# A change to a kernel

A Trainium2 kernel in raw Bass. Each change is traced through the code before it is run; then its result is given, and at the end why.

## The inputs

From the reference program:

~~~python
kernel_name = 'mk_gnn_preln_d2_gnn_r8_5d7da8'
~~~

The reference program's inputs, by name, type and shape:

~~~text
x: float32 [6250, 512]
src: int32 [100000]
dst: int32 [100000]
edge_attr_4: float32 [100000, 4]
edge_attr_8: float32 [100000, 8]
L0_gnn_W0: float32 [512, 512]
L0_gnn_b0: float32 [512]
L0_gnn_lw0: float32 [512, 512]
L0_gnn_lb0: float32 [512]
L0_gnn_g0: float32 [512]
L0_gnn_be0: float32 [512]
L0_gnn_W1: float32 [512, 512]
L0_gnn_b1: float32 [512]
L0_gnn_lw1: float32 [512, 512]
L0_gnn_lb1: float32 [512]
L0_gnn_g1: float32 [512]
L0_gnn_be1: float32 [512]
L0_gnn_pw: float32 [512, 512]
L0_gnn_pb: float32 [512]
L1_gnn_W_up0: float32 [128, 128]
L1_gnn_W_up1: float32 [128, 128]
L1_gnn_W_mlp1: float32 [8, 64]
L1_gnn_W_mlp2: float32 [64, 64]
L1_gnn_W_mlp3: float32 [64, 64]
L1_gnn_W_mlp4: float32 [64, 512]
L1_gnn_W_out0: float32 [256, 128]
L1_gnn_W_out1: float32 [256, 128]
~~~

## The kernel

This version passes the check below. Parts that the changes do not touch are left out, as marked.

~~~python
from contextlib import ExitStack
import concourse.bass as bass
from concourse import mybir
P = 128
N, D, E = 6250, 512, 100000
NW = (N + P - 1) // P
NPAD = NW * P
TAIL = N - (NW - 1) * P
NT = 784
NG = NT // 2
NB = 8
NK = 6
NV = 4
BT = 4
LAG = 1
NU = 4
KC = D // P
HID = 64
RB = 8
EPS = 1e-5
SILU_2MOM = 1.679177
AVG = 10.0
ALU = mybir.AluOpType
ACT = mybir.ActivationFunctionType
# ... lines 25 to 28 left out
X = mybir.AxisListType.X
def build(nc, a, out):
    with ExitStack() as ctx:
        def sb(name, shape, dt=F32):
            return ctx.enter_context(nc.sbuf_tensor(name, shape, dt))
        def sem(name):
            return ctx.enter_context(nc.semaphore(name))
        def dram(name, shape, dt=F32):
            return nc.dram_tensor(name, shape, dt).ap()
# ... lines 38 to 45 left out
        bank = [ctx.enter_context(nc.psum_tensor(f"bank{i}", [P, D], F32)) for i in range(8)]
        src_i = sb("src_i", [P, NT + BT], I32)
        dst_f = sb("dst_f", [P, NT])
        y_t = sb("y_t", [P, NT * 4])
# ... lines 50 to 65 left out
        W = {k: dense_w[:, i, :, :] for i, k in enumerate(("W0", "lw0", "W1", "lw1", "pw"))}
# ... lines 67 to 72 left out
        bia = {k: sb("v_" + k, [P, D]) for k in ("b1", "lb1", "g1", "be1", "pb")}
        ring = sb("ring", [P, NK * BT * D])
        ring_h = ring[:, :].bitcast(F16).rearrange("p (b k n) -> p b k n", b=NK, k=BT)
        for i, k in enumerate(("b0", "g0", "be0")):
            bia[k] = ring[:, 10752 + i * D:10752 + (i + 1) * D]
# ... lines 78 to 110 left out
        ohp_b = ohp[:, :, :, :].rearrange("p (b a) k n -> p b (a k) n", b=NV)
        ring_b = ring[:, :].bitcast(F16).rearrange("p (b k h n) -> p b k h n", b=NK, k=BT, h=2)
        idx_b = sb("idx", [P, NK, BT], I32)
        idx = idx_b[:, :, :].rearrange("p b (a k) -> p (b a) k", k=2)
        tw = sb("tw", [P, 2 * D], F16)
# ... lines 116 to 118 left out
        AT = sb("AT", [P, 8, P])
# ... lines 120 to 144 left out
        def s(name):
            return sem(name)
# ... lines 147 to 161 left out
        n_g, n_hi, n_tr, n_ht, n_mm, n_hl = (s("norm_affine_ready"), s("norm_table_high"), s("norm_turned"),
                                             s("norm_transposed"), s("norm_projected"), s("norm_loop_ready"))
        hl_st = [s(f"loop0_stored{i}") for i in range(2)]
        sq_ready, sq_sum, nrm_max, nrm_root = (s("squares_ready"), s("squares_summed"), s("column_norm_ready"),
                                               s("column_norm_root"))
        def peeled(eng, stages):
            depth = max(d for d, _ in stages)
            for w in range(depth + 1):
                for d, f in stages:
                    if w - d >= 0:
                        f(w - d)
            with eng.Fori(depth + 1, NW) as w:
                for d, f in stages:
                    f(w - d)
            for w in range(NW, NW + depth):
                for d, f in stages:
                    if w - d < NW:
                        f(w - d)
        def tiles(eng, stages):
            depth = max(d for d, _ in stages)
            first = depth + depth % 2 + 2
            def at(tile):
                for d, f in stages:
                    if 0 <= tile - d < NW:
                        f(tile - d, (tile - d) // 2, (tile - d) % 2)
            for tile in range(first):
                at(tile)
            with eng.Fori(first // 2, NW // 2) as j:
                for b in range(2):
                    for d, f in stages:
                        f(j * 2 + (b - d), j + (b - d) // 2, (b - d) % 2)
            for tile in range(NW - NW % 2, NW + depth):
                at(tile)
        def before(eng, sm, tile, back=2):
            if not isinstance(tile, int) or tile >= back:
                eng.wait_ge(sm, tile - (back - 1))
        def after(eng, sm, w, per=1):
            if isinstance(w, int):
                if w > 0:
                    eng.wait_ge(sm, w * per)
            else:
                eng.wait_ge(sm, w * per)
        def looped(eng, body, n):
            body(0)
            with eng.Fori(1, n) as i:
                body(i)
        def rows(t, w):
            return t[w * P:(w + 1) * P, :] if isinstance(w, int) else t[bass.ds(w * P, P), :]
        def col(t, w):
            return t[:, w:w + 1] if isinstance(w, int) else t[:, bass.ds(w, 1)]
        def window_range(eng, w):
            at = w * 2
            if isinstance(w, int):
                la, ha = rng[0:1, at:at + 1], rng[0:1, at + 1:at + 2]
            else:
                la, ha = rng[0:1, bass.ds(at, 1)], rng[0:1, bass.ds(w * 2 + 1, 1)]
            return eng.value_load(la, min_val=0, max_val=NG - 2), eng.value_load(ha, min_val=2, max_val=NG)
        def block_range(eng, w):
            if isinstance(w, int):
                la, ha = rngb[0:1, 0, w:w + 1], rngb[0:1, 1, w:w + 1]
            else:
                la, ha = rngb[0:1, 0, bass.ds(w, 1)], rngb[0:1, 1, bass.ds(w, 1)]
            return eng.value_load(la, min_val=0, max_val=NT // BT - 1), eng.value_load(ha, min_val=1, max_val=NT // BT)
        def pick(eng, sel, lo, hi, body):
            if hi - lo == 1:
                body(lo)
                return
            mid = (lo + hi) // 2
            with eng.If(sel < mid):
                pick(eng, sel, lo, mid, body)
            with eng.Else():
                pick(eng, sel, mid, hi, body)
        def over_windows(eng, window):
            window(0)
            window(1)
            with eng.Fori(2, NW - 1) as w:
                window(w)
            window(NW - 1)
        block = ctx.enter_context(nc.Block())
        def gcn_sems(L):
            names = ("used", "idx_ready", "onehot", "arrived", "sum_done", "self_in", "hl_in", "y_read",
                     "relu_done", "stats", "std", "scale")
            if L == 0:
                names += ("r_stored", "tab_stored", "hl_stored", "tn", "h1_ready", "turned", "at_ready", "dense_done",
                          "high", "tab_ready", "hl_ready")
            else:
                names += ("r0_in", "xs_ready", "xs_turned", "xT_ready", "proj_done", "x_in", "x1_ready", "x1_stored",
                          "h_ready", "h_turned", "hT_ready", "up_done", "up_ready", "up_stored")
            S = {k: s(f"gcn{L}_{k}") for k in names}
            S["got"] = [s(f"gcn{L}_gathered{k}") for k in range(NK)]
            return S
        G = [gcn_sems(0), gcn_sems(1)]
        w_bank = [[bank[2], bank[3]], [bank[7], bank[5]]]
        m_bank = [bank[4], bank[6]]
        M = {k: s("tp_" + k) for k in (
            "idx_ready", "w_done", "w13", "t2", "q0", "p2", "u_used", "w_read", "onehot", "seg_done",
            "sum_done", "mA", "mB", "turned", "mT_a", "mT_b", "o_done", "x1_in", "out_ready", "stored")}
        M["got"] = [s(f"tp_gathered{k}") for k in range(NU)]
        M["hid_in"] = [s(f"tp_hidden_in{k}") for k in range(2)]
        @block.sync
        def _(sp):
            for t, k in ((src_i[:, 0:NT], "src_t"), (dst_i, "dst_t"), (dst_g, "dst_g"), (y_t[:, :], "ea_t")):
                sp.dma_start(t, a[k]).then_inc(s_edge, 16)
            for k in bia:
                sp.dma_start(bia[k][:, :], a[k].rearrange("(a d) -> a d", a=1).broadcast_to([P, D])).then_inc(s_small, 16)
            sp.dma_start(wup[:, 0, :], a["W_up0"]).then_inc(s_small, 16)
            sp.dma_start(wup[:, 1, :], a["W_up1"]).then_inc(s_small, 16)
            sp.dma_start(wo[:, 0:2, :], a["W_out0"].rearrange("(c p) n -> p c n", p=P)).then_inc(s_small, 16)
            sp.dma_start(wo[:, 2:4, :], a["W_out1"].rearrange("(c p) n -> p c n", p=P)).then_inc(s_small, 16)
            sp.wait_ge(s_wz, 3)
            for t, k, n in ((w1, "W_mlp1", RB), (w2, "W_mlp2", HID), (w3, "W_mlp3", HID)):
                for h in range(2):
                    sp.dma_start(t[h * n:(h + 1) * n, h * HID:(h + 1) * HID], a[k]).then_inc(s_small, 16)
            for h in range(2):
                for c, f in enumerate((0, 2, 1, 3)):
                    sp.dma_start(w4[h * HID:(h + 1) * HID, c * P:(c + 1) * P],
                                 a["W_mlp4"][:, f * P:(f + 1) * P]).then_inc(s_small, 16)
            sp.wait_ge(s_gext, 1)
            sp.dma_start(ext_d.rearrange("a (p q) -> p a q", q=4), ext[:, :, :]).then_inc(s_extst, 16)
            for k in W:
                sp.dma_start(W[k][:, :, :], a[k].rearrange("(c p) n -> p c n", p=P)).then_inc(s_big, 16)
            sp.wait_ge(s_extst, 16)
            sp.dma_start(extb[:, :, :], ext_d.rearrange("(o a) g -> o a g", o=1).broadcast_to([NW, 2, NG])).then_inc(s_extld, 16)
            def load_x(tile, q, b):
                before(sp, n_h, tile)
                if isinstance(tile, int) and tile == NW - 1:
                    sp.dma_start(xin[0:TAIL, b, :], a["x"][N - TAIL:N, :]).then_inc(x_in[b], 16)
                else:
                    sp.dma_start(xin[:, b, :], rows(a["x"], tile)).then_inc(x_in[b], 16)
            def store_table(tile, q, b):
                sp.wait_ge(n_out, tile + 1)
                sp.dma_start(rows(tab_d[0], tile), tout[:, b, :]).then_inc(t_st[b], 16)
                sp.wait_ge(n_hl, tile + 1)
                sp.dma_start(rows(hl_d[0], tile), hl_out[b][:, :]).then_inc(hl_st[b], 16)
            sp.wait_ge(s_rcol, 1)
            sp.dma_start(rng_d, rcol_i[:, :]).then_inc(s_rst, 16)
            sp.wait_ge(s_rst, 16)
            sp.dma_start(rng[:, :], rng_d.rearrange("(o w) k -> o (w k)", o=1).broadcast_to([P, 2 * NW])).then_inc(s_rld, 16)
            tiles(sp, [(0, load_x), (8, store_table)])
            for b in range(2):
                sp.wait_ge(t_st[b], 16 * (NW // 2 + 1 - b))
                sp.wait_ge(hl_st[b], 16 * (NW // 2 + 1 - b))
            for L in range(2):
                S = G[L]
                def load_self(w, S=S, L=L):
                    after(sp, S["sum_done"], w)
                    sp.dma_start(tw[:, :], rows(tab_d[L], w)).then_inc(S["self_in"], 16)
                def load_hl(w, S=S, L=L):
                    after(sp, S["y_read"], w)
                    sp.dma_start(hlw[:, :], rows(hl_d[L], w)).then_inc(S["hl_in"], 16)
                def store_r(w, S=S):
                    sp.wait_ge(S["relu_done"], w + 1)
                    sp.dma_start(rows(r0_d, w), r[:, :]).then_inc(S["r_stored"], 16)
                def store_tab(w, S=S):
                    sp.wait_ge(S["tab_ready"], w + 1)
                    sp.dma_start(rows(tab_d[1], w), tout[:, 0, :]).then_inc(S["tab_stored"], 16)
                def store_hl(w, S=S):
                    sp.wait_ge(S["hl_ready"], w + 1)
                    sp.dma_start(rows(hl_d[1], w), agg[:, :]).then_inc(S["hl_stored"], 16)
                def load_r0(w, S=S):
                    after(sp, S["xs_ready"], w)
                    sp.dma_start(r0w[:, :], rows(r0_d, w)).then_inc(S["r0_in"], 16)
                def load_x(w, S=S):
                    after(sp, S["x1_ready"], w)
                    if isinstance(w, int) and w == NW - 1:
                        sp.dma_start(xw[0:TAIL, :], a["x"][N - TAIL:N, :]).then_inc(S["x_in"], 16)
                    else:
                        sp.dma_start(xw[:, :], rows(a["x"], w)).then_inc(S["x_in"], 16)
                def store_x1(w, S=S):
                    sp.wait_ge(S["x1_ready"], w + 1)
                    sp.dma_start(rows(x1_d, w), x1[:, :]).then_inc(S["x1_stored"], 16)
                def store_up(w, S=S):
                    sp.wait_ge(S["up_ready"], w + 1)
                    sp.dma_start(rows(up_d, w), uo[:, :]).then_inc(S["up_stored"], 16)
# ... lines 336 to 346 left out
            sp.reg_mov(c, 1)
            def hidden(w):
                lo, hi = window_range(sp, w)
                with sp.Fori(lo, hi) as g:
                    n = sp.snap(c)
                    def load(b):
                        sp.wait_ge(M["w_done"], n)
                        sp.reg_add(c, c, 1)
                        sp.dma_start(hid[:, b, :], hid_d[bass.ds(g, 1), :, :].rearrange("g p e -> p (g e)")).then_inc(
                            M["hid_in"][b], 16)
                    pick(sp, sp.snap(n % 2), 0, 2, load)
            def load_x1(w):
                after(sp, M["out_ready"], w)
                sp.dma_start(xw[:, :], rows(x1_d, w)).then_inc(M["x1_in"], 16)
            def store_out(w):
                sp.wait_ge(M["out_ready"], w + 1)
                if isinstance(w, int) and w == NW - 1:
                    sp.dma_start(out[N - TAIL:N, :], x1[0:TAIL, :]).then_inc(M["stored"], 16)
                else:
                    sp.dma_start(rows(out, w), x1[:, :]).then_inc(M["stored"], 16)
            peeled(sp, [(0, hidden), (2, store_out), (1, load_x1)])
            sp.wait_ge(M["stored"], 16 * NW)
        @block.gpsimd
        def _(g_):
            g_.iota(iota_i[:, :], [[1, P]], base=0, channel_multiplier=0).then_inc(s_cst, 1)
            g_.iota(pid_i[:, :], [[1, 1]], base=0, channel_multiplier=1).then_inc(s_cst, 1)
            g_.iota(asc_i[:, :], [[1, NG]], base=1, channel_multiplier=0).then_inc(s_cst, 1)
            g_.iota(wlo_i[:, :], [[1, 1]], base=0, channel_multiplier=P).then_inc(s_cst, 1)
            g_.memset(eps[:, :], EPS).then_inc(s_cst, 1)
            g_.memset(zeros[:, :], 0.0).then_inc(s_cst, 1)
            g_.memset(src_i[:, NT:], 0).then_inc(s_cst, 1)
            g_.memset(ones, 1.0).then_inc(s_cst, 1)
            g_.memset(w1[:, :], 0.0).then_inc(s_wz, 1)
            g_.memset(w2[:, :], 0.0).then_inc(s_wz, 1)
            g_.memset(w3[:, :], 0.0).then_inc(s_wz, 1)
            def affine(tile, q, b):
                g_.wait_ge(n_t, tile + 1)
                g_.tensor_tensor(tn[:, b, :], tn[:, b, :], bia["g0"][:, :], ALU.mult)
                g_.drain()
                before(g_, n_tr, tile)
                g_.tensor_tensor(t32[:, b, :], tn[:, b, :], bia["be0"][:, :], ALU.add).then_inc(n_g, 1)
            tiles(g_, [(0, affine)])
            def gathers(S, table, name, buffers, ring_v, idx_t):
                c = g_.alloc_register(f"pool_{name}_count")
                g_.reg_mov(c, 1)
                def body(w):
                    lo, hi = window_range(g_, w)
                    with g_.Fori(lo, hi) as g:
                        n = g_.snap(c)
                        g_.wait_ge(S["u_used"], n)
                        def gather(b):
                            g_.tensor_copy(idx_t[:, b, :], src_i[:, bass.ds(g * 2, 2)]).then_inc(S["idx_ready"], 1)
                            g_.wait_ge(S["idx_ready"], c)
                            g_.reg_add(c, c, 1)
                            for k in range(2):
                                g_.indirect_dma_start(ring_v[:, b, k, :], None, table,
                                                      bass.IndirectOffsetOnAxis(idx_t[:, b, k:k + 1], 0)).then_inc(S["got"][b], 16)
                        pick(g_, g_.snap(n % buffers), 0, buffers, gather)
                peeled(g_, [(0, body)])
            def gathers_ahead(S, table, name):
                c = g_.alloc_register(f"pool_{name}_count")
                g_.reg_mov(c, 1)
                d = g_.alloc_register(f"pool_{name}_copied")
                g_.reg_mov(d, 0)
                free = [g_.alloc_register(f"pool_{name}_free{b}") for b in range(NK)]
                for b in range(NK):
                    g_.reg_mov(free[b], NV)
                def body(w):
                    lo, hi = block_range(g_, w)
                    n = g_.snap(c)
                    slot, first = g_.snap(n % NK), g_.snap(lo * BT)
                    if not isinstance(w, int) or w > 0:
                        last = g_.snap(d)
                        g_.wait_ge(S["idx_ready"], last)
                    g_.reg_add(d, d, 1)
                    g_.tensor_copy(idx_b[:, bass.ds(slot, 1), :].rearrange("p b k -> p (b k)"),
                                   src_i[:, bass.ds(first, BT)]).then_inc(S["idx_ready"], 1)
                    with g_.Fori(lo, hi) as g:
                        n = g_.snap(c)
                        copied, ahead = g_.snap(d), g_.snap(g * BT + BT)
                        landed = g_.snap((n + (NK - 1 - LAG)) // NK * (16 * BT))
                        visited = g_.snap(n + w + (NV + 1))
                        def gather(b):
                            def row(k):
                                g_.indirect_dma_start(ring_h[:, b, k, :], None, table,
                                                      bass.IndirectOffsetOnAxis(idx_b[:, b, k:k + 1], 0)).then_inc(S["got"][b], 16)
                            g_.wait_ge(S["used"], free[b])
                            g_.reg_mov(free[b], visited)
                            g_.wait_ge(S["idx_ready"], copied)
                            g_.reg_add(d, d, 1)
                            row(0)
                            row(1)
                            g_.tensor_copy(idx_b[:, (b + 1) % NK, :], src_i[:, bass.ds(ahead, BT)]).then_inc(S["idx_ready"], 1)
                            row(2)
                            with g_.If(n > LAG):
                                g_.wait_ge(S["got"][(b - LAG) % NK], landed)
                                g_.nop().then_inc(S["arrived"], 1)
                            row(3)
                            g_.reg_add(c, c, 1)
                        pick(g_, g_.snap(n % NK), 0, NK, gather)
                peeled(g_, [(0, body)])
                total = g_.snap(c)
                for b in range(NK):
                    g_.wait_ge(S["got"][b], g_.snap((total + (NK - 2 - (b - 1) % NK)) // NK * (16 * BT)))
                g_.nop().then_inc(S["arrived"], LAG)
                last = g_.snap(d)
                g_.wait_ge(S["idx_ready"], last)
                g_.nop().then_inc(S["idx_ready"], 1)
            g_.wait_ge(s_edge, 64)
            g_.wait_ge(s_blocks, 1)
            for b in range(2):
                g_.wait_ge(t_st[b], 16 * (NW // 2 + 1 - b))
                g_.wait_ge(hl_st[b], 16 * (NW // 2 + 1 - b))
            gathers_ahead(G[0], tab_d[0], "gcn0")
            g_.wait_ge(G[0]["tab_stored"], 16 * NW)
            gathers_ahead(G[1], tab_d[1], "gcn1")
            g_.wait_ge(G[1]["up_stored"], 16 * NW)
            gathers(M, up_d, "tp", NU, ring_u, idx)
        @block.scalar
        def _(ac):
            ac.wait_ge(s_small, 16 * (len(bia) + 4 + 6 + 8))
            ac.mul(w1[:, :], w1[:, :], RB ** -0.5)
            for t in (w2, w3):
                ac.mul(t[:, :], t[:, :], SILU_2MOM * HID ** -0.5)
            ac.mul(w4[:, 0:3 * P], w4[:, 0:3 * P], SILU_2MOM * HID ** -0.5)
            ac.mul(w4[:, 3 * P:], w4[:, 3 * P:], SILU_2MOM * HID ** -0.5 * 3 ** -0.5)
            ac.mul(wup[:, :, :], wup[:, :, :], P ** -0.5)
            ac.mul(wo[:, :, :], wo[:, :, :], (2 * P) ** -0.5 / AVG)
            ac.drain()
            ac.nop().then_inc(s_wsc, 1)
            ac.wait_ge(s_big, 16 * len(W))
            for L, k in enumerate(("W0", "W1")):
                if L > 0:
                    ac.wait_ge(sq_sum, L)
                ac.activation(wsq[:, :, :], W[k][:, :, :], ACT.Square).then_inc(sq_ready, 1)
            ac.wait_ge(nrm_max, 1)
            ac.activation(bound[:, :, 7], bound[:, :, 7], ACT.Sqrt).then_inc(nrm_root, 1)
            ac.wait_ge(deg_ready, 1)
            ac.activation(rdeg[:, :], rdeg[:, :], ACT.Sqrt).then_inc(deg_sq, 1)
            def std1(tile, q, b):
                ac.wait_ge(n_st1, tile + 1)
                ac.activation(mv[:, b, 2:3], mv[:, b, 1:2], ACT.Sqrt, bias=eps[:, 0:1]).then_inc(n_sd1, 1)
            def relu1(tile, q, b):
                ac.wait_ge(n_rs1, tile + 1)
                before(ac, n_t, tile)
                ac.activation(hrel[:, b, :], xin[:, b, :], ACT.Relu, bias=mv[:, b, 4:5], scale=mv[:, b, 3:4]).then_inc(n_h, 1)
            def std2(tile, q, b):
                ac.wait_ge(n_st2, tile + 1)
                ac.activation(mv2[:, b, 2:3], mv2[:, b, 1:2], ACT.Sqrt, bias=eps[:, 0:1]).then_inc(n_sd2, 1)
            def scaled1(tile, q, b):
                ac.wait_ge(n_rs2, tile + 1)
                before(ac, n_g, tile)
                ac.activation(tn[:, b, :], hrel[:, b, :], ACT.Identity, bias=mv2[:, b, 4:5],
                              scale=mv2[:, b, 3:4]).then_inc(n_t, 1)
            def copy_turned(tile, q, b):
                ac.wait_ge(n_tr, tile + 1)
                before(ac, n_mm, tile)
                ac.copy(AT[:, b * 4:b * 4 + 4, :], bank[b][:, :].rearrange("p (c n) -> p c n", c=4)).then_inc(n_ht, 1)
            def table_high(tile, q, b):
                ac.wait_ge(n_mm, tile + 1)
                after(ac, t_st[b], q, 16)
                ac.mul(tout[:, b, 0:D], bank[2 + b][:, :], col(dup[:, 0, :], tile)).then_inc(n_hi, 1)
            tiles(ac, [(3, scaled1), (7, table_high), (5, copy_turned), (1, relu1), (2, std2), (0, std1)])
            ac.wait_ge(s_blocks, 1)
            for L in range(2):
                S = G[L]
                def relu_r(w, S=S, L=L):
                    ac.wait_ge(S["y_read"], w + 1)
                    if L == 0:
                        after(ac, S["r_stored"], w, 16)
                    else:
                        after(ac, S["xs_ready"], w)
                    ac.activation(r[:, :], yb[:, :], ACT.Relu).then_inc(S["relu_done"], 1)
                def std(w, S=S):
                    ac.wait_ge(S["stats"], w + 1)
                    ac.activation(mv[:, 0, 2:3], mv[:, 0, 1:2], ACT.Sqrt, bias=eps[:, 0:1]).then_inc(S["std"], 1)
                def scaled(w, S=S):
                    ac.wait_ge(S["scale"], w + 1)
                    after(ac, S["h1_ready"], w)
                    ac.activation(tn[:, 0, :], r[:, :], ACT.Identity, bias=mv[:, 0, 4:5],
                                  scale=mv[:, 0, 3:4]).then_inc(S["tn"], 1)
                def copy_at(w, S=S):
                    ac.wait_ge(S["turned"], w + 1)
                    after(ac, S["dense_done"], w)
                    ac.copy(AT[:, 0:4, :], bank[1][:, :].rearrange("p (c n) -> p c n", c=4)).then_inc(S["at_ready"], 1)
                def high(w, S=S):
                    ac.wait_ge(S["dense_done"], w + 1)
                    after(ac, S["tab_stored"], w, 16)
                    ac.mul(tout[:, 0, 0:D], bank[2][:, :], col(dup[:, 1, :], w)).then_inc(S["high"], 1)
                def copy_xT(w, S=S):
                    ac.wait_ge(S["xs_turned"], w + 1)
                    after(ac, S["proj_done"], w)
                    ac.copy(xT[:, :, :], bank[1][:, :].rearrange("p (c n) -> p c n", c=4)).then_inc(S["xT_ready"], 1)
                def relu_h(w, S=S):
                    ac.wait_ge(S["scale"], w + 1)
                    after(ac, S["h_turned"], w)
                    ac.activation(hrel[:, 0, :], x1[:, :], ACT.Relu, bias=mv[:, 0, 4:5],
                                  scale=mv[:, 0, 3:4]).then_inc(S["h_ready"], 1)
                def copy_hT(w, S=S):
                    ac.wait_ge(S["h_turned"], w + 1)
                    after(ac, S["up_done"], w)
                    ac.copy(hT[:, :, :], bank[3][:, :].rearrange("p (c n) -> p c n", c=4)).then_inc(S["hT_ready"], 1)
                def up_out(w, S=S):
                    ac.wait_ge(S["up_done"], w + 1)
                    after(ac, S["up_stored"], w, 16)
                    ac.copy(uo[:, :], bank[7][:, :]).then_inc(S["up_ready"], 1)
                def act1(i):
                    ac.wait_ge(m1, i + 1)
                    if not isinstance(i, int) or i > 0:
                        ac.wait_ge(m2, i)
                    ac.activation(hA[:, 0, :], bank[4][:, :], ACT.Silu).then_inc(a1, 1)
                def act2(i):
                    ac.wait_ge(m2, i + 1)
                    if not isinstance(i, int) or i > 0:
                        ac.wait_ge(m3, i)
                    ac.activation(hB[:, 0, :], bank[5][:, :], ACT.Silu).then_inc(a2, 1)
                def act3(i):
                    ac.wait_ge(m3, i + 1)
                    to = hC[:, i % 2, :] if isinstance(i, int) else hC[:, bass.ds(i % 2, 1), :].rearrange("p b n -> p (b n)")
                    ac.activation(to, bank[6][:, :], ACT.Silu).then_inc(a3, 1)
                def load_ef(i):
                    if not isinstance(i, int) or i > 1:
                        ac.wait_ge(ef_in, i * 16)
                        ac.wait_ge(m1, i - 1)
                    to = ef[:, i % 2, :] if isinstance(i, int) else ef[:, bass.ds(i % 2, 1), :].rearrange("p b n -> p (b n)")
                    ac.dma_start(to, a["ef_t"][:, bass.ds(i * D, D)]).then_inc(ef_in, 16)
                def store_hid(i):
                    ac.wait_ge(a3, i + 1)
                    if not isinstance(i, int) or i > 0:
                        ac.wait_ge(hid_out, i * 16)
                    of = hC[:, i % 2, :] if isinstance(i, int) else hC[:, bass.ds(i % 2, 1), :].rearrange("p b n -> p (b n)")
                    ac.dma_start(hid_d[bass.ds(i * 4, 4), :, :].rearrange("g p e -> p g e"),
                                 of.rearrange("p (g e) -> p g e", g=4)).then_inc(hid_out, 16)
                if L == 1:
                    c = ac.alloc_register("act_radial_count")
                    ac.reg_mov(c, 1)
                    def radial(w, c=c):
                        lo, hi = block_range(ac, w)
                        with ac.Fori(lo, hi) as g:
                            n = ac.snap(c)
                            with ac.If(n < NG // 4 - 3):
                                act3(n)
                                act2(n + 1)
                                act1(n + 2)
                                store_hid(n)
                                load_ef(n + 3)
                            ac.reg_add(c, c, 1)
# ... lines 594 to 620 left out
            ac.wait_ge(hid_out, 16 * (NG // 4))
            ac.nop().then_inc(M["w13"], 1)
            ac.nop().then_inc(M["p2"], 1)
            lo_r, hi_r = ac.alloc_register("act_tp_lo"), ac.alloc_register("act_tp_hi")
            def weigh(g):
                n = ac.snap(c)
                def pair(u):
# ... lines 628 to 630 left out
                    ac.drain()
                    ac.wait_ge(M["got"][u], ac.snap((n + (NU - 1)) // NU * 32))
                    for k in range(2):
                        ins = ac.mul(q0[:, b, k, :], ring_u[:, u, k, P:2 * P], yg[:, b, 4 * k + 1:4 * k + 2])
# ... lines 635 to 647 left out
                    ac.reg_add(c, c, 1)
                pick(ac, ac.snap(n % NU), 0, NU, pair)
            def first_pair(w):
                lo, hi = window_range(ac, w)
                ac.reg_mov(lo_r, lo)
                ac.reg_mov(hi_r, hi)
                weigh(lo)
            def rest(w):
                with ac.Fori(ac.snap(lo_r) + 1, ac.snap(hi_r)) as g:
                    weigh(g)
            def keep_a(w):
                ac.wait_ge(M["sum_done"], w + 1)
                after(ac, M["turned"], w)
                ac.copy(mA[:, :], bank[0][:, :]).then_inc(M["mA"], 1)
            def copy_mT(w):
                ac.wait_ge(M["turned"], w + 1)
                after(ac, M["o_done"], w)
                ac.copy(mT[:, 0:4, :], bank[4][:, :].rearrange("p (c n) -> p c n", c=4)).then_inc(M["mT_a"], 1)
            def window(w):
                rest(w)
                if not isinstance(w, int) or w < NW - 1:
                    first_pair(w + 1)
                keep_a(w)
                copy_mT(w)
# ... lines 672 to 674 left out
        def _(ve):
# ... lines 676 to 682 left out
            ve.drain()
            ve.nop().then_inc(s_gext, 1)
            ve.tensor_copy(hi_f[:, :], hi_i[:, :])
            ve.tensor_copy(lo_f[:, :], lo_i[:, :])
# ... lines 687 to 699 left out
            def degree_onehots(j):
                for b in range(2):
                    if not isinstance(j, int):
                        ve.wait_ge(oh_used, j * 2 - 1 + b)
                    at = bass.ds((j * 2 + b) * 8, 8)
                    ve.tensor_tensor(ohl[:, b, :, :], iota_t[:, :, :], lo_f[:, at].unsqueeze(1).broadcast_to([P, P, 8]),
                                     ALU.is_equal)
                    ve.tensor_tensor(ohh[:, b, :, :], iota_t[:, 0:NW, :], hi_f[:, at].unsqueeze(1).broadcast_to([P, NW, 8]),
                                     ALU.is_equal).then_inc(oh_rdy, 1)
# ... lines 709 to 732 left out
            ve.drain()
            ve.nop().then_inc(nrm_max, 1)
            for L in range(2):
                for i, k in enumerate((f"g{L}", f"be{L}")):
# ... lines 737 to 767 left out
            ve.drain()
            ve.nop().then_inc(deg_ready, 1)
            def stats(src, b, s_t=st, m_t=mv):
                ve.bn_stats(s_t[:, b, :], src)
                ve.drain()
                return ve.bn_aggr(m_t[:, b, 0:2], s_t[:, b, :])
            def scale(b, m_t=mv):
                ve.reciprocal(m_t[:, b, 3:4], m_t[:, b, 2:3])
                ve.drain()
                return ve.scalar_tensor_tensor(out=m_t[:, b, 4:5], in0=m_t[:, b, 0:1], scalar=-1.0, in1=m_t[:, b, 3:4],
                                               op0=ALU.mult, op1=ALU.mult)
            def stats1(tile, q, b):
                ve.wait_ge(x_in[b], (q + 1) * 16)
                before(ve, n_h, tile)
                stats(xin[:, b, :], b).then_inc(n_st1, 1)
            def scale1(tile, q, b):
                ve.wait_ge(n_sd1, tile + 1)
                scale(b).then_inc(n_rs1, 1)
            def stats2(tile, q, b):
                ve.wait_ge(n_h, tile + 1)
                before(ve, n_t, tile)
                stats(hrel[:, b, :], b, st2, mv2).then_inc(n_st2, 1)
            def scale2(tile, q, b):
                ve.wait_ge(n_sd2, tile + 1)
                scale(b, mv2).then_inc(n_rs2, 1)
            def table_low(tile, q, b):
                ve.wait_ge(n_hi, tile + 1)
                ve.scalar_tensor_tensor(out=tout[:, b, D:], in0=bank[2 + b][:, :], scalar=col(dup[:, 0, :], tile),
                                        in1=tout[:, b, 0:D], op0=ALU.mult, op1=ALU.subtract).then_inc(n_out, 1)
                after(ve, hl_st[b], q, 16)
                ve.tensor_tensor(hl_out[b][:, :], bank[4 + b][:, :], bia["b0"][:, :], ALU.add).then_inc(n_hl, 1)
# ... lines 799 to 819 left out
            ve.drain()
            ve.nop().then_inc(s_blocks, 1)
            for L in range(2):
                S = G[L]
# ... lines 824 to 826 left out
                def onehots(w, S=S, c=c, end=end):
                    lo, hi = block_range(ve, w)
                    def onehot(ids, g, v):
                        ve.tensor_tensor(ohp_b[:, bass.ds(v % NV, 1), :, :].rearrange("p b k e -> p (b k) e"),
                                         ids.unsqueeze(1).broadcast_to([P, BT, P]),
                                         dst_f[:, bass.ds(g * BT, BT)].unsqueeze(2).broadcast_to([P, BT, P]),
                                         ALU.is_equal).then_inc(S["onehot"], 1)
                        ve.reg_add(c, c, 1)
                    ve.drain()
                    if not isinstance(w, int) or w > 0:
                        last, v = ve.snap(end), ve.snap(c)
                        ve.tensor_scalar(iota_s[:, :], iota_w[:, :], col(apart, w), None, ALU.add)
                        ve.drain()
                        ve.wait_ge(S["used"], v)
                        onehot(iota_s[:, :], last, v)
                    ve.reg_mov(end, hi - 1)
                    with ve.Fori(lo, hi) as g:
                        v = ve.snap(c)
                        ve.wait_ge(S["used"], v)
                        onehot(iota_w[:, :], g, v)
                    ve.drain()
                    ve.tensor_scalar(iota_w[:, :], iota_w[:, :], float(P), None, ALU.add)
                def layer_out(w, S=S, L=L):
                    ve.wait_ge(S["sum_done"], w + 1)
                    ve.wait_ge(S["hl_in"], (w + 1) * 16)
                    after(ve, S["relu_done"], w)
                    ve.scalar_tensor_tensor(out=yb[:, :], in0=bank[0][:, :], scalar=col(dse[:, L, :], w), in1=hlw[:, :],
                                            op0=ALU.mult, op1=ALU.add).then_inc(S["y_read"], 1)
                def second_norm(w, S=S):
                    ve.wait_ge(S["relu_done"], w + 1)
                    stats(r[:, :], 0).then_inc(S["stats"], 1)
                    ve.wait_ge(S["std"], w + 1)
                    scale(0).then_inc(S["scale"], 1)
                    ve.wait_ge(S["tn"], w + 1)
                    after(ve, S["turned"], w)
                    ve.tensor_tensor(t32[:, 0, :], tn[:, 0, :], bia["g1"][:, :], ALU.mult)
                    ve.drain()
                    ve.tensor_tensor(t32[:, 0, :], t32[:, 0, :], bia["be1"][:, :], ALU.add).then_inc(S["h1_ready"], 1)
                def low(w, S=S):
                    ve.wait_ge(S["high"], w + 1)
                    ve.scalar_tensor_tensor(out=tout[:, 0, D:], in0=bank[2][:, :], scalar=col(dup[:, 1, :], w),
                                            in1=tout[:, 0, 0:D], op0=ALU.mult, op1=ALU.subtract).then_inc(S["tab_ready"], 1)
                    after(ve, S["hl_stored"], w, 16)
                    ve.tensor_tensor(agg[:, :], bank[3][:, :], bia["b1"][:, :], ALU.add).then_inc(S["hl_ready"], 1)
                def project_in(w, S=S):
                    ve.wait_ge(S["relu_done"], w + 1)
                    ve.wait_ge(S["r0_in"], (w + 1) * 16)
                    after(ve, S["xs_turned"], w)
                    ve.tensor_tensor(xs[:, :], r[:, :], r0w[:, :], ALU.add).then_inc(S["xs_ready"], 1)
# ... lines 876 to 894 left out
            ve.wait_ge(G[1]["up_ready"], NW)
            ve.nop().then_inc(M["u_used"], NU)
            ve.nop().then_inc(M["w_read"], 1)
            ve.tensor_copy(iota_w[:, :], iota[:, :])
            lo_r, hi_r = ve.alloc_register("dve_tp_lo"), ve.alloc_register("dve_tp_hi")
            def messages(g):
                n = ve.snap(c)
                def pair(ub):
# ... lines 903 to 932 left out
                    ve.reg_add(c, c, 1)
                pick(ve, ve.snap(n % NU), 0, NU, pair)
            def first_pair(w):
                lo, hi = window_range(ve, w)
                ve.reg_mov(lo_r, lo)
                ve.reg_mov(hi_r, hi)
                messages(lo)
            def rest(w):
                with ve.Fori(ve.snap(lo_r) + 1, ve.snap(hi_r)) as g:
                    messages(g)
                ve.drain()
                ve.tensor_scalar(iota_w[:, :], iota_w[:, :], float(P), None, ALU.add)
                ve.drain()
            def keep_b(w):
                ve.wait_ge(M["sum_done"], w + 1)
                after(ve, M["turned"], w)
                ve.tensor_copy(mB[:, :], bank[1][:, :]).then_inc(M["mB"], 1)
            def copy_mT(w):
                ve.wait_ge(M["turned"], w + 1)
                after(ve, M["o_done"], w)
                ve.tensor_copy(mT[:, 4:8, :], m_bank[1][:, :].rearrange("p (c n) -> p c n", c=4)).then_inc(M["mT_b"], 1)
            def finish(w):
                ve.wait_ge(M["x1_in"], (w + 1) * 16)
                ve.wait_ge(M["o_done"], w + 1)
                after(ve, M["stored"], w, 16)
                ve.tensor_tensor(x1[:, 0:P], xw[:, 0:P], bank[6][:, 0:P], ALU.add)
                ve.tensor_tensor(x1[:, P:].rearrange("p (v m) -> p v m", m=3), xw[:, P:].rearrange("p (v m) -> p v m", m=3),
                                 bank[6][:, P:].rearrange("p (m v) -> p v m", m=3), ALU.add).then_inc(M["out_ready"], 1)
            def window(w):
                rest(w)
                if not isinstance(w, int) or w > 0:
                    finish(w - 1)
                if not isinstance(w, int) or w < NW - 1:
                    first_pair(w + 1)
                keep_b(w)
                copy_mT(w)
# ... lines 969 to 973 left out
        def _(pe):
            pe.wait_ge(s_wsc, 1)
            def touch(t, n, start):
                return pe.matmul(t, zeros[:, 0:P], zeros[:, 0:n], start=start, stop=not start, skip_group_check=True)
            def degrees(j, b):
                pe.wait_ge(oh_rdy, j * 2 + 1 + b)
                for t in range(8):
                    ins = pe.matmul(bank[6][:, 0:NW], ohl[:, b, :, t], ohh[:, b, :, t], start=False, stop=False,
                                    skip_group_check=True)
                ins.then_inc(oh_used, 1)
            def histogram(j):
                degrees(j, 0)
                degrees(j, 1)
            touch(bank[6][:, 0:NW], NW, True)
            looped(pe, histogram, NT // 16)
            touch(bank[6][:, 0:NW], NW, False).then_inc(deg_sum, 1)
            for L in range(2):
                pe.wait_ge(sq_ready, L + 1)
                for i in range(KC):
                    ins = pe.matmul(bank[7 - 2 * L][:, :], ones, wsq[:, i, :], start=(i == 0), stop=(i == KC - 1))
                ins.then_inc(sq_sum, 1)
            pe.wait_ge(deg_ready, 1)
            def turn_tile(tile, q, b):
                pe.wait_ge(n_g, tile + 1)
                before(pe, n_ht, tile)
                for i in range(4):
                    ins = pe.transpose(bank[b][:, i * P:(i + 1) * P], t32[:, b, i * P:(i + 1) * P], ident[:, :])
                ins.then_inc(n_tr, 1)
            def project_tile(tile, q, b):
                pe.wait_ge(n_ht, tile + 1)
                before(pe, n_out, tile)
                before(pe, n_hl, tile)
                for i in range(4):
                    pe.matmul(bank[2 + b][:, :], AT[:, b * 4 + i, :], W["W0"][:, i, :], start=(i == 0), stop=(i == 3))
                for i in range(4):
                    ins = pe.matmul(bank[4 + b][:, :], AT[:, b * 4 + i, :], W["lw0"][:, i, :], start=(i == 0),
                                    stop=(i == 3))
                ins.then_inc(n_mm, 1)
            tiles(pe, [(0, turn_tile), (1, project_tile)])
            pe.wait_ge(n_hl, NW)
            pe.wait_ge(s_blocks, 1)
            for L in range(2):
                S = G[L]
                c = pe.alloc_register(f"pe_gcn{L}_count")
                pe.reg_mov(c, 1)
                v_r = pe.alloc_register(f"pe_gcn{L}_visits")
                pe.reg_mov(v_r, 1)
                pe.nop().then_inc(S["used"], NV)
                def layer1(i):
                    pe.wait_ge(ef_in, (max(i, 1) + 1) * 16 if isinstance(i, int) else i * 16 + 16)
                    if not isinstance(i, int) or i > 0:
                        pe.wait_ge(a1, i)
                    at = ef[:, i % 2, :] if isinstance(i, int) else ef[:, bass.ds(i % 2, 1), :].rearrange("p b n -> p (b n)")
                    pe.matmul(bank[4][:, :], w1[:, :], at, start=True, stop=True).then_inc(m1, 1)
                def layer2(i):
                    pe.wait_ge(a1, i + 1)
                    if not isinstance(i, int) or i > 0:
                        pe.wait_ge(a2, i)
                    pe.matmul(bank[5][:, :], w2[:, :], hA[:, 0, :], start=True, stop=True).then_inc(m2, 1)
                def layer3(i):
                    pe.wait_ge(a2, i + 1)
                    if not isinstance(i, int) or i > 0:
                        pe.wait_ge(a3, i)
                    pe.matmul(bank[6][:, :], w3[:, :], hB[:, 0, :], start=True, stop=True).then_inc(m3, 1)
                def edge_sum(w, S=S, L=L, c=c, v_r=v_r):
                    lo, hi = block_range(pe, w)
                    after(pe, S["y_read"], w)
                    def visit(slot, at, first):
                        for k in range(BT):
                            for h in range(2):
                                ins = pe.matmul(bank[0][:, :],
                                                ohp_b[:, bass.ds(at, 1), k, :].rearrange("p b n -> p (b n)"),
                                                ring_b[:, bass.ds(slot, 1), k, h, :].rearrange("p b n -> p (b n)"),
                                                start=(first and k == 0 and h == 0), stop=False, skip_group_check=True)
                        ins.then_inc(S["used"], 1)
                        pe.reg_add(v_r, v_r, 1)
                    if not isinstance(w, int) or w > 0:
                        v, n = pe.snap(v_r), pe.snap(c)
                        slot, at = pe.snap((n - 1) % NK), pe.snap(v % NV)
                        pe.wait_ge(S["onehot"], v)
                        visit(slot, at, True)
                    else:
                        touch(bank[0][:, :], D, True)
                    with pe.Fori(lo, hi) as g:
                        v, n = pe.snap(v_r), pe.snap(c)
                        slot, at = pe.snap(n % NK), pe.snap(v % NV)
                        pe.wait_ge(S["arrived"], n)
                        pe.wait_ge(S["onehot"], v)
                        visit(slot, at, False)
                        if L == 1:
                            with pe.If(n < NG // 4 - 3):
                                layer3(n)
                                layer2(n + 1)
                                layer1(n + 2)
                        pe.reg_add(c, c, 1)
                    pe.wait_ge(S["self_in"], (w + 1) * 16)
                    pe.matmul(bank[0][:, :], ident_h[:, :], tw[:, 0:D], start=False, stop=False, skip_group_check=True)
                    pe.matmul(bank[0][:, :], ident_h[:, :], tw[:, D:], start=False, stop=True,
                              skip_group_check=True).then_inc(S["sum_done"], 1)
                def turn(w, S=S):
                    pe.wait_ge(S["h1_ready"], w + 1)
                    after(pe, S["at_ready"], w)
                    for i in range(4):
                        ins = pe.transpose(bank[1][:, i * P:(i + 1) * P], t32[:, 0, i * P:(i + 1) * P], ident[:, :])
                    ins.then_inc(S["turned"], 1)
                def dense(w, S=S):
                    pe.wait_ge(S["at_ready"], w + 1)
                    after(pe, S["tab_ready"], w)
                    after(pe, S["hl_ready"], w)
                    for i in range(4):
                        pe.matmul(bank[2][:, :], AT[:, i, :], W["W1"][:, i, :], start=(i == 0), stop=(i == 3))
                    for i in range(4):
                        ins = pe.matmul(bank[3][:, :], AT[:, i, :], W["lw1"][:, i, :], start=(i == 0), stop=(i == 3))
                    ins.then_inc(S["dense_done"], 1)
                def turn_xs(w, S=S):
                    pe.wait_ge(S["xs_ready"], w + 1)
                    after(pe, S["xT_ready"], w)
                    for i in range(4):
                        ins = pe.transpose(bank[1][:, i * P:(i + 1) * P], xs[:, i * P:(i + 1) * P], ident[:, :])
                    ins.then_inc(S["xs_turned"], 1)
                def project(w, S=S):
                    pe.wait_ge(S["xT_ready"], w + 1)
                    after(pe, S["x1_ready"], w)
                    for i in range(4):
                        ins = pe.matmul(bank[2][:, :], xT[:, i, :], W["pw"][:, i, :], start=(i == 0), stop=(i == 3))
                    ins.then_inc(S["proj_done"], 1)
                def turn_h(w, S=S):
                    pe.wait_ge(S["h_ready"], w + 1)
                    after(pe, S["hT_ready"], w)
                    for i in range(4):
                        sr = hrel[:, 0, 0:P] if i == 0 else hrel[:, 0, P:].rearrange("p (u m) -> p m u", m=3)[:, i - 1, :]
                        ins = pe.transpose(bank[3][:, i * P:(i + 1) * P], sr, ident[:, :])
                    ins.then_inc(S["h_turned"], 1)
                def up(w, S=S):
                    pe.wait_ge(S["hT_ready"], w + 1)
                    after(pe, S["up_ready"], w)
                    for i in range(4):
                        ins = pe.matmul(bank[7][:, i * P:(i + 1) * P], hT[:, i, :], wup[:, min(i, 1), :], start=True, stop=True)
                    ins.then_inc(S["up_done"], 1)
                if L == 0:
                    peeled(pe, [(2, turn), (0, edge_sum), (2, dense), (3, lambda w: None)])
                else:
                    layer1(0)
                    layer2(0)
                    layer1(1)
                    layer3(0)
                    layer2(1)
                    layer1(2)
                    peeled(pe, [(2, turn_xs), (4, turn_h), (0, edge_sum), (2, project), (4, up)])
                    last = NG // 4 - 1
                    layer3(last - 2)
                    layer2(last - 1)
                    layer1(last)
                    layer3(last - 1)
                    layer2(last)
                    layer3(last)
                    pe.wait_ge(a3, NG // 4)
            c = pe.alloc_register("pe_tp_count")
            pe.reg_mov(c, 1)
            pe.wait_ge(G[1]["up_ready"], NW)
            pe.wait_ge(G[1]["y_read"], NW)
            pe.wait_ge(G[1]["x1_ready"], NW)
            pe.nop().then_inc(M["w_done"], 2)
            pe.nop().then_inc(M["seg_done"], 2)
            def edge_weights(n, b):
                pe.wait_ge(M["hid_in"][b], 16 if isinstance(n, int) else pe.snap((n + 1) // 2 * 16))
                pe.wait_ge(M["w_read"], n)
                pe.wait_ge(M["w13"], n)
                for h in range(2):
                    for k in range(2):
                        ins = pe.matmul(w_bank[k][h][:, 0:2 * P], hid[k * HID:(k + 1) * HID, b, :],
                                        w4[k * HID:(k + 1) * HID, h * 2 * P:(h + 1) * 2 * P], start=True, stop=True)
                ins.then_inc(M["w_done"], 1)
            def sum_pair(n, b):
                pe.wait_ge(M["u_used"], n + NU)
                pe.wait_ge(M["p2"], n + 1)
                for k in range(2):
                    for h in range(2):
                        ins = pe.matmul(bank[h][:, :], oh[:, b, k, :], msg[:, b, k, h, :], start=False, stop=False,
                                        skip_group_check=True)
                ins.then_inc(M["seg_done"], 1)
            def turn_m(w):
                pe.wait_ge(M["mA"], w + 1)
                pe.wait_ge(M["mB"], w + 1)
                after(pe, M["mT_a"], w)
                after(pe, M["mT_b"], w)
                after(pe, M["out_ready"], w)
                for i in range(8):
                    sr = (mA if i < 4 else mB)[:, (i % 4) * P:(i % 4 + 1) * P]
                    ins = pe.transpose(m_bank[i // 4][:, (i % 4) * P:(i % 4 + 1) * P], sr, ident[:, :])
                ins.then_inc(M["turned"], 1)
            def out_product(w):
                pe.wait_ge(M["mT_a"], w + 1)
                pe.wait_ge(M["mT_b"], w + 1)
                after(pe, M["out_ready"], w)
                for i in range(4):
                    first, second = (0, 4) if i == 0 else (4 + i, i)
                    o = bank[6][:, i * P:(i + 1) * P]
                    pe.matmul(o, mT[:, first, :], wo[:, 0 if i == 0 else 2, :], start=True, stop=False)
                    ins = pe.matmul(o, mT[:, second, :], wo[:, 1 if i == 0 else 3, :], start=False, stop=True)
                ins.then_inc(M["o_done"], 1)
            def weights_ahead():
                n = pe.snap(c)
                def step(b):
                    edge_weights(n, b)
                    sum_pair(n - 1, 1 - b)
                pick(pe, pe.snap(n % 2), 0, 2, step)
                pe.reg_add(c, c, 1)
            def window(w):
                lo, hi = window_range(pe, w)
                after(pe, M["mA"], w)
                after(pe, M["mB"], w)
                touch(bank[0][:, :], D, True)
                touch(bank[1][:, :], D, True)
                if not isinstance(w, int) or w > 0:
                    turn_m(w - 1)
                with pe.Fori(lo + 1, hi) as g:
                    weights_ahead()
                if not isinstance(w, int) or w > 0:
                    out_product(w - 1)
                if not isinstance(w, int) or w < NW - 1:
                    weights_ahead()
                else:
                    n = pe.snap(c)
                    pick(pe, pe.snap(n % 2), 0, 2, lambda b: sum_pair(n - 1, 1 - b))
                touch(bank[0][:, :], D, False)
                touch(bank[1][:, :], D, False).then_inc(M["sum_done"], 1)
            edge_weights(1, 1)
            pe.reg_add(c, c, 1)
# ... lines 1203 to 1205 left out
_SHORT = {"W0": "L0_gnn_W0", "b0": "L0_gnn_b0", "lb0": "L0_gnn_lb0", "g0": "L0_gnn_g0", "be0": "L0_gnn_be0",
# ... lines 1207 to 1210 left out
def kernel(**inputs):
# ... lines 1212 to 1229 left out
    for name, v in laid.items():
        v = _np.ascontiguousarray(v)
        arrays[f"in_{name}_dram"] = v
        args[name] = nc.dram_tensor(f"in_{name}_dram", v.shape, _mybir.dt.from_np(v.dtype), kind="ExternalInput").ap()
    out = nc.dram_tensor("out_0_dram", (N, D), _mybir.dt.float32, kind="ExternalOutput").ap()
# ... lines 1235 to 1238 left out
~~~

## The check

Each version is built for the chip and then run in the instruction-level simulator with its race detector on. The run must end, and the outputs must be finite and agree with the reference within bounds. A version can fail by a data race, a semaphore race, a deadlock, NaN or inf, wrong values, a read of memory that it has not written, or a refusal by the build. The simulator fills memory that was never written with NaN and refuses most reads of bytes that still belong to an earlier tile.

## Change 1, to the kernel above

~~~diff
--- before.py
+++ after.py
@@ -239,7 +239,7 @@
             window(NW - 1)
         block = ctx.enter_context(nc.Block())
         def gcn_sems(L):
-            names = ("used", "idx_ready", "onehot", "arrived", "sum_done", "self_in", "hl_in", "y_read",
+            names = ("used", "idx_ready", "onehot", "sum_done", "self_in", "hl_in", "y_read",
                      "relu_done", "stats", "std", "scale")
             if L == 0:
                 names += ("r_stored", "tab_stored", "hl_stored", "tn", "h1_ready", "turned", "at_ready", "dense_done",
@@ -424,7 +424,7 @@
                     with g_.Fori(lo, hi) as g:
                         n = g_.snap(c)
                         copied, ahead = g_.snap(d), g_.snap(g * BT + BT)
-                        landed = g_.snap((n + (NK - 1 - LAG)) // NK * (16 * BT))
+                        landed = g_.snap(n // NK * (16 * BT))
                         visited = g_.snap(n + w + (NV + 1))
                         def gather(b):
                             def row(k):
@@ -436,19 +436,14 @@
                             g_.reg_add(d, d, 1)
                             row(0)
                             row(1)
+                            with g_.If(n > NK - 1):
+                                g_.wait_ge(S["got"][(b + 1) % NK], landed)
                             g_.tensor_copy(idx_b[:, (b + 1) % NK, :], src_i[:, bass.ds(ahead, BT)]).then_inc(S["idx_ready"], 1)
                             row(2)
-                            with g_.If(n > LAG):
-                                g_.wait_ge(S["got"][(b - LAG) % NK], landed)
-                                g_.nop().then_inc(S["arrived"], 1)
                             row(3)
                             g_.reg_add(c, c, 1)
                         pick(g_, g_.snap(n % NK), 0, NK, gather)
                 peeled(g_, [(0, body)])
-                total = g_.snap(c)
-                for b in range(NK):
-                    g_.wait_ge(S["got"][b], g_.snap((total + (NK - 2 - (b - 1) % NK)) // NK * (16 * BT)))
-                g_.nop().then_inc(S["arrived"], LAG)
                 last = g_.snap(d)
                 g_.wait_ge(S["idx_ready"], last)
                 g_.nop().then_inc(S["idx_ready"], 1)
@@ -1057,7 +1052,8 @@
                     with pe.Fori(lo, hi) as g:
                         v, n = pe.snap(v_r), pe.snap(c)
                         slot, at = pe.snap(n % NK), pe.snap(v % NV)
-                        pe.wait_ge(S["arrived"], n)
+                        landed = pe.snap((n + (NK - 1)) // NK * (16 * BT))
+                        pick(pe, pe.snap(n % NK), 0, NK, lambda b: pe.wait_ge(S["got"][b], landed))
                         pe.wait_ge(S["onehot"], v)
                         visit(slot, at, False)
                         if L == 1:
~~~

### Trace

1. The diff, hunk by hunk.
- Hunk 1 removes the name "arrived" from `gcn_sems`, so `S["arrived"]` no longer exists in `G[0]` or `G[1]`.
- Hunk 2 changes Pool's `landed` to `n // NK * 64`.
- Hunk 3 adds a wait on `got[(b+1)%NK]` under `If(n > 5)` before the index copy into `idx_b[:, (b+1)%NK, :]`. It removes the lagged wait on `got[(b-1)%NK]` and the `arrived` increment.
- Hunk 3, second part, removes `total`, the six final waits on `got[b]` and the last `arrived` increment.
- Hunk 4 makes PE wait on `got[n%NK]` for `(n+5)//6*64` through `pick`, in place of `arrived`. It touches `ring_b`, bank[0] and PE registers.

2. Leftover names. The printed uses of "arrived" were two on Pool and one on PE, and all three are removed. The bodies of `pair`, `messages`, `weigh` and `residual` are partly left out and are not guessed at; their printed lines use `M["got"]`, which is a different list.

3. PE wait value. `c` starts at 1 on both Pool and PE, and both walk the same `block_range`, so block n goes to slot n%6. Each block makes four `row` DMAs of +16, which is 64.
- n=1: slot 1, first use, (6//6)*64 = 64.
- n=6: slot 0, first use, 11//6*64 = 64.
- n=7: slot 1, second use, 12//6*64 = 128.
- n=100: slot 4, uses 4, 10, …, 100 make 17, and 105//6 = 17, so 1088.
The value is the full count through block n. The old final formula for slot 1 at total=8 gives (8+4)//6 = 2 uses, which agrees.

4. Can a later gather's increments meet PE's wait? The Trainium skill, "DMA: Bandwidth & Descriptors", warns that a second DMA in flight on one semaphore can fill the count. The next DMAs on `got[b]` are those of block n+6, behind `g_.wait_ge(S["used"], free[b])`. `free[b]` was set to `visited = n + w + 5`. `used` starts at NV=4 and gains 1 per visit. Block n in window w is visit n+w, because each window after 0 adds one extra visit. After that visit `used` = n+w+4. The value n+w+5 therefore needs one visit more.
For n=1, w=0, block 7 waits for `used` ≥ 6, which means visits 1 and 2 are complete. Both follow PE's wait for block 1 in PE's stream. So the increments past 64 are ordered after that wait.

5. The extra visit. At the start of a window, `visit((n-1)%NK, at, True)` rereads the previous block's slot with no `got` wait. PE already waited for block n-1 in its own loop trip. The "+1" in step 4 covers this reread before the slot is refilled. The ring's read-after-write edge is now direct from the DMA to PE.

6. Pool's new wait value. In trip n, slot (n+1)%6 last held block n-5.
- n=6: slot 1, one use, 6//6*64 = 64.
- n=11: slot 0, block 6, one use, 11//6*64 = 64.
- n=12: slot 1, blocks 1 and 7, 128.
For n ≤ 5 the slot had no earlier gather in this layer: n=5 writes slot 0, first used by block 6. The next increments on that semaphore come from block n+1, which Pool issues after this wait. The count is exact, and the copy cannot overwrite indices that block n-5's DMAs still read.

7. The copy at window start. `g_.tensor_copy(idx_b[:, ds(slot,1), :], …)` writes slot n%6 with only `idx_ready ≥ last` in front of it. The earlier readers of that slot are block n-6's DMAs. Trip n-1 waited on `got[n%6]` for (n-1)//6*64 whenever n-1 > 5, and that is block n-6's full count: n=7 gives 64 on slot 1. For n ≤ 6 there is no earlier reader in this layer. The write-after-write against trip n-1's copy ahead is ordered by `idx_ready ≥ last`.

8. Deadlock. Pool's `got` wait is on DMAs it issued five trips earlier. PE's wait for block n needs Pool to pass `used ≥ free[b]`, which is visit (n-6)+w'+1. That visit comes before block n in PE's order and needs, among other waits, `got` of at most block n-5 and a one-hot. The one-hot waits `used ≥ v`, which runs four visits ahead. PE no longer needs Pool to reach trip n+1, so one dependency is gone and no cycle appears.

9. The removed final waits, layer 0 to layer 1. Layer 1's first copy writes `idx_b` slot 1, and its gathers refill `ring_h` with `free` = 4 on the fresh `G[1]["used"]`. Are layer 0's gathers finished by then? Pool passes `g_.wait_ge(G[0]["tab_stored"], 16 * NW)` first. The chain runs backwards: `store_tab` waits `tab_ready`, `low` waits `high`, `high` waits `dense_done`, then `at_ready`, `turned`, `h1_ready`, `tn`, `scale`, `relu_done`, `y_read` and `sum_done`. `sum_done` = 49 is incremented by a matmul that follows PE's `got` waits for every block. Every layer-0 gather is thus complete before Pool goes on, with that order carried through semaphores.

10. Layer 1 to the tensor-product gathers. `gathers(M, up_d, "tp", NU, ring_u, idx)` writes `idx`, a view of `idx_b`, after `up_stored ≥ 16*NW`. `store_up` waits `up_ready`, which follows `up_done`. In the peeled order `up` has depth 4, so `up(48)` comes after `edge_sum(48)` in PE's stream and after all its `got` waits. Pool's last copy ahead is still closed by `wait_ge(S["idx_ready"], last)`, which stays. No gather is left in flight unwaited at the kernel's end.

11. The new PE construct. `pick(pe, …)` and a wait on a snapped value are already used on PE in `edge_weights` and `weights_ahead`, so the instruction forms exist on this engine. Each leaf holds one `wait_ge`, and `landed` is snapped before the branch. Its neighbours are the `onehot` wait and the matmuls, which now sit after the join, and every path passes exactly one wait. The change adds two snaps and nested conditions to each copy of `edge_sum` that `peeled` emits. The Trainium skill does not say how many registers a sequencer has, so the register total cannot be formed from the code. Pool drops `total` and six final snaps. No SBUF or PSUM space changes.

12. Weighing. Steps 3 and 6 give exact counts. Steps 4, 5, 7, 9 and 10 each close on a printed wait. The riskiest new access is layer 1's first write to `idx_b` and the ring without the final `got` waits. It is closed by `g_.wait_ge(G[0]["tab_stored"], 16 * NW)` together with PE's per-block `got` wait. Next in risk is the shared `got[b]` counter, closed by `g_.wait_ge(S["used"], free[b])`. A build refusal over PE registers remains possible but is not shown by any printed line. The forecast is a pass.

Verdict before the run: it passes the check (chance of passing: 77 in 100).

### Result

The version passed the check. It also gave the right result on a Trainium2 chip.

## Why change 1 passed

A near version failed with a data race:

~~~text
RaceCondition: Single-core race (core 0)
WRITE(idx) without proper synchronization with prior op READ(idx) that updates gcn0_gathered1 to 16, but this WRITE only waited on gcn0_gathered1 >= 0.
Prior Instruction I-825 :  PL DMACopy out=[dt.float16@ring_set+4096:[[24576, 128], [1, 1024]]] in=[dt.float16@tab0_d_set:[[1024, 6272], [1, 1024]], dt.int32@idx_set+4:[[24, 128], [1, 1]], R[Pool_last_index_823]] queue=qPoolDynamic mode=Copy oob_is_err=True cce_op=AluOpType.bypass single_packet=False ant_dge_precooked=False  update:S[gcn0_gathered1]+=16
[cut]
~~~

From that version to this one:

~~~diff
--- before.py
+++ after.py
@@ -425,4 +425,5 @@
                         n = g_.snap(c)
                         copied, ahead = g_.snap(d), g_.snap(g * BT + BT)
+                        landed = g_.snap(n // NK * (16 * BT))
                         visited = g_.snap(n + w + (NV + 1))
                         def gather(b):
@@ -436,4 +437,6 @@
                             row(0)
                             row(1)
+                            with g_.If(n > NK - 1):
+                                g_.wait_ge(S["got"][(b + 1) % NK], landed)
                             g_.tensor_copy(idx_b[:, (b + 1) % NK, :], src_i[:, bass.ds(ahead, BT)]).then_inc(S["idx_ready"], 1)
                             row(2)
~~~

The weak place is Pool's copy ahead, `g_.tensor_copy(idx_b[:, (b + 1) % NK, :], …)`. In trip n it overwrites the index slot that block n-5's four gathers read. The rule comes from the code and the message: a gather's index operand may be overwritten only once that gather is known complete, here by a wait on its completion semaphore. The Trainium skill, "DMA: Bandwidth & Descriptors", says that only the full count means a DMA has finished.

The passing kernel covered this with its lagged wait on `got[(b - LAG) % NK]`, which in trip 2 asked 64 of slot 1. The change removes that wait and adds `g_.wait_ge(S["got"][(b + 1) % NK], landed)` with `landed = n // NK * 64`, which is 64 on slot 1 at n=6.

The near version lacks this wait. I-825 reads `idx_set+4` and writes `ring_set+4096`, which is slot 1, k=0, and it takes `gcn0_gathered1` to 16, so it is `row(0)` of block 1. The write is not printed, but the first write to slot 1 after block 1's gathers is trip 6's copy ahead; the copy at a window's start reaches slot 1 again at n=7 at the earliest. There `free[0]` is still NV=4, which `used` holds from the start, so in trip 6 no order from block 1's gathers reaches Pool through PE. This matches "only waited on gcn0_gathered1 >= 0".

The removed final waits are covered by PE's per-block `got` wait followed by `tab_stored` and `up_stored`.

The trace in hindsight. The forecast was right. Step 6 decided it, with step 7: the counts 64, 64 and 128 for n=6, 11 and 12 recount correctly, as does 1088 in step 3. Step 12 ranked layer 1's first write as riskiest; the near version's race lies at step 6's copy.

Step 2 is false in "their printed lines use `M["got"]`": one printed line does, in the `pair` of `weigh`; `messages` prints none, and `residual` is not printed at all. That step rested on left-out lines for the absence of other `S["arrived"]` uses, and the pass settles it. The pass also settles step 11's doubt over PE registers, since the kernel was built.

To carry over. When a wait on a gather's completion semaphore moves from the issuing engine to the consumer, list what else the old wait ordered, here the rewrite of the index slot that the gather reads. Test the first wrap of the ring, where the slot-free wait is still met by its initial value.
